# A change to a kernel

A Trainium2 kernel in Tile for eight cores. Each change is traced through the code before it is run; then its result is given, and at the end why.

## The inputs

From the reference program:

~~~python
kernel_name = 'mk_xattn_ffn_d1_seqx_r2_be86ed'
~~~

The reference program's inputs, by name, type and shape, before any split over the cores:

~~~text
x: bfloat16 [2, 2048, 512]
ctx_1024: bfloat16 [2, 77, 512]
mask_Bx1x1xS2_ff1: bfloat16 [2, 1, 1, 77]
L0_xattn_wq: bfloat16 [512, 512]
L0_xattn_bq: bfloat16 [512]
L0_xattn_wk: bfloat16 [512, 512]
L0_xattn_bk: bfloat16 [512]
L0_xattn_wv: bfloat16 [512, 512]
L0_xattn_bv: bfloat16 [512]
L0_xattn_wo: bfloat16 [512, 512]
L0_xattn_bo: bfloat16 [512]
L0_ffn_w_q: bfloat16 [512, 2048]
L0_ffn_bn_gamma: bfloat16 [2048]
L0_ffn_bn_beta: bfloat16 [2048]
L0_ffn_keys: bfloat16 [8, 128, 2, 128]
L0_ffn_down_embed: bfloat16 [16384, 512]
L0_ffn_up_embed: bfloat16 [16384, 512]
~~~

## The kernel

This version passes the check below.

~~~python
import concourse.bass as bass
import concourse.tile as tile
from concourse import mybir
F32 = mybir.dt.float32
F32R = mybir.dt.float32r
BF = mybir.dt.bfloat16
U16 = mybir.dt.uint16
U32 = mybir.dt.uint32
ALU = mybir.AluOpType
ACT = mybir.ActivationFunctionType
AX = mybir.AxisListType
GROUPS = [list(range(8))]
def input_shard_spec():
    return {
        "x": ("core_a", ("core_b", "hbm"), None),
        "ctx_1024": ("core_a", None, None),
        "mask_Bx1x1xS2_ff1": ("core_a", None, None, None),
    }
def kernel(tc, ins, outs):
    nc = tc.nc
    x_d = ins["x"][0]
    ctx_d = ins["ctx_1024"][0]
    mask_d = ins["mask_Bx1x1xS2_ff1"]
    wd_d, wu_d = ins["L0_ffn_down_embed"], ins["L0_ffn_up_embed"]
    out = outs[0]
    NT, H, S2 = 4, 16, 77
    ND = 256
    from contextlib import ExitStack
    with ExitStack() as st:
        cp = st.enter_context(tc.sbuf_pool(name="const", bufs=1))
        wk = st.enter_context(tc.sbuf_pool(name="work", bufs=2))
        ps = st.enter_context(tc.psum_pool(name="ps", bufs=1))
        big = st.enter_context(tc.sbuf_pool(name="big", bufs=1))
        class At:
            def __init__(self, start, end):
                self.o, self.end = start, end
            def tile(self, shape, dt, name, **kw):
                n = 1
                for v in shape[1:]:
                    n *= v
                n = -(-n * {BF: 2, U16: 2}.get(dt, 4) // 32) * 32
                t = big.tile(shape, dt, name=name, tag=name, offset=self.o)
                self.o += n
                assert self.o <= self.end, (name, self.o, self.end)
                return t
        GEND = 128 * ND * 2
        SOFF = GEND + 32 * 4 * ND * 2
        XOFF = SOFF + 3 * 4096
        HEND = XOFF
        ap = At(GEND, GEND + 28672)
        sa = At(SOFF, HEND)
        def over(shape, dt, name, offset):
            return big.tile(shape, dt, name=name, tag=name, offset=offset)
        QOFF, KOFF = 32768, GEND + 28672
        cnt = [0, 0]
        def psA(shape, dt=F32):
            cnt[0] += 1
            if cnt[0] % 5 < 3:
                return ps.tile(shape, dt, name="psA", tag="psA", bufs=3)
            return ps.tile(shape, dt, name="psG", tag="psG", bufs=2)
        def psB(shape, dt=F32):
            return ps.tile(shape, dt, name="psB", tag="psB", bufs=2)
        nc.scalar.preload_act_table_set("natural_log_exp_and_others")
        x_sb = over([128, NT, 512], BF, "x_sb", XOFF)
        xv = x_d.rearrange("(j p) d -> p j d", p=128)
        nc.sync.dma_start(out=x_sb[:, 0:2, :], in_=xv[:, 0:2, :])
        ctx_sb = ap.tile([S2, 512], BF, name="ctx_sb")
        nc.scalar.dma_start(out=ctx_sb[:], in_=ctx_d)
        nc.sync.dma_start(out=x_sb[:, 2:4, :], in_=xv[:, 2:4, :])
        early = ExitStack()
        ep = early.enter_context(tc.sbuf_pool(name="early", bufs=1))
        dn_own = ep.tile([128, 16, 512], BF, name="dn_own")
        dT_own = over([128, 16, 4, 128], BF, "dT_own", SOFF - 16384)
        wqf = over([128, 4, 2048], F32R, "wqf", 0)
        W = {}
        rzo = ap.o
        for n in ("wk", "wq", "wv", "wo"):
            W[n] = ap.tile([128, 4, 512], BF, name=n)
        def loadw(n, e):
            e.dma_start(out=W[n][:], in_=ins["L0_xattn_" + n].rearrange("(k p) e -> p k e", p=128))
        loadw("wk", nc.scalar)
        loadw("wq", nc.sync)
        pid = nc.sync.partition_id()
        for i in range(4):
            nc.sync.dma_start(out=dn_own[:, 4 * i:4 * i + 4, :], in_=wd_d[bass.ds(pid * 2048 + 512 * i, 512), :].rearrange("(i p) d -> p i d", p=128))
        loadw("wv", nc.sync)
        loadw("wo", nc.sync)
        rows = ap.tile([40, 128], BF, name="rows")
        nc.gpsimd.dma_start(out=rows[32:36, :], in_=ins["L0_xattn_bq"].rearrange("(e p) -> e p", p=128))
        nc.gpsimd.dma_start(out=rows[36:40, :], in_=ins["L0_xattn_bk"].rearrange("(e p) -> e p", p=128))
        nc.gpsimd.dma_start(out=rows[0:16, :], in_=ins["L0_ffn_bn_gamma"].rearrange("(e p) -> e p", p=128))
        nc.gpsimd.dma_start(out=rows[16:32, :], in_=ins["L0_ffn_bn_beta"].rearrange("(e p) -> e p", p=128))
        brow = ap.tile([1, 2, 512], BF, name="brow")
        mrep = ap.tile([128, S2], BF, name="mrep")
        nc.scalar.dma_start(out=mrep[:], in_=mask_d[0, 0, 0, :].partition_broadcast(128))
        mcol = ap.tile([S2, 1], BF, name="mcol")
        with nc.allow_non_contiguous_dma("mask column"):
            nc.scalar.dma_start(out=mcol[:], in_=mask_d[0, 0, 0, :].unsqueeze(1))
        nc.scalar.dma_start(out=brow[:, 0, :], in_=ins["L0_xattn_bv"][None, :])
        nc.scalar.dma_start(out=brow[:, 1, :], in_=ins["L0_xattn_bo"][None, :])
        wqb = over([128, 4, 2048], BF, "wqb", QOFF)
        wq_v = ins["L0_ffn_w_q"].rearrange("(k p) e -> p k e", p=128)
        for k in range(4):
            nc.sync.dma_start(out=wqb[:, k, :], in_=wq_v[:, k, :])
        keys_sb = ep.tile([128, 8, 256], BF, name="keys_sb")
        nc.sync.dma_start(out=keys_sb[:], in_=ins["L0_ffn_keys"].rearrange("h k p d -> k h (p d)"))
        ident = cp.tile([128, 128], BF, name="ident")
        nc.gpsimd.memset(ident[:], 1.0)
        nc.gpsimd.affine_select(out=ident[:], in_=ident[:], pattern=[[-1, 128]], compare_op=ALU.is_equal, fill=0.0, base=0, channel_multiplier=1)
        ones = cp.tile([128, 128], BF, name="ones")
        nc.vector.memset(ones[:], 1.0)
        epst = cp.tile([128, 1], F32, name="epst")
        nc.vector.memset(epst[:], 1e-5)
        iota8 = cp.tile([128, 8, 8], BF, name="iota8")
        nc.gpsimd.iota(iota8[:], pattern=[[1, 8], [0, 8]], base=0, channel_multiplier=0, allow_small_or_imprecise_dtypes=True)
        nm = ap.tile([128, NT, 128], BF, name="nm")
        nc.gpsimd.memset(nm[:], 0.0)
        identf = cp.tile([128, 128], F32, name="identf")
        nc.gpsimd.tensor_copy(identf[:], ident[:])
        selc = ap.tile([128, 4], F32, name="selc")
        nc.vector.tensor_reduce(selc[:], ident[:].rearrange("p (q g) -> p g q", g=32)[:, 0:4, :], axis=AX.X, op=ALU.add)
        sel = ap.tile([128, 4, S2], BF, name="sel")
        nc.vector.tensor_copy(sel[:], selc[:].unsqueeze(2).to_broadcast([128, 4, S2]))
        ENG = mybir.EngineType
        ms = ExitStack()
        ms.enter_context(tc.manual_schedule(engines={ENG.PE, ENG.DVE, ENG.Activation}))
        def ln_stats(mv, j, xin):
            st6 = wk.tile([128, 6], F32, name="st6", bufs=4)
            nc.vector.bn_stats(st6[:], xin)
            nc.vector.bn_aggr(mv[:, j, :], st6[:])
        def ln_rstd(rs, mv):
            nc.scalar.activation(rs, mv, ACT.Ln, bias=epst[:])
            nc.scalar.activation(rs, rs, ACT.Exp, scale=-0.5)
        def psX(hf, shape, dt=F32):
            if hf:
                return ps.tile(shape, dt, name="psG", tag="psG", bufs=2)
            return ps.tile(shape, dt, name="psA", tag="psA", bufs=3)
        SC = 32.0 ** -0.5
        colT = cp.tile([128, 40], F32, name="colT")
        mv1 = ap.tile([128, NT, 2], F32, name="mv1")
        rs1 = ap.tile([128, NT], F32, name="rs1")
        xnT = over([128, 4, 512], BF, "xnT", KOFF + 16384)
        qT = ep.tile([128, 4, 512], BF, name="qT")
        mb = ap.tile([128, S2], BF, name="mb")
        mcb = ap.tile([S2, 1], BF, name="mcb")
        mcf = ap.tile([S2, 1], F32, name="mcf")
        ctxT = ap.tile([128, 4, S2], BF, name="ctxT")
        kT = ap.tile([128, 4, S2], BF, name="kT")
        v_sb = ap.tile([S2, 512], BF, name="v_sb")
        nmT = ap.tile([128, 512], BF, name="nmT")
        aT = over([S2, 2, 4, 4, 256], BF, "aT", QOFF + 16384)
        cT = sa.tile([128, 4, 512], BF, name="cT")
        x1 = cp.tile([128, NT, 512], BF, name="x1")
        x2g = cp.tile([128, 2, 512], BF, name="x2g")
        x2T = ep.tile([128, 4, 512], F32R, name="x2T")
        x2Tb = cp.tile([128, 4, ND], BF, name="x2Tb")
        mv2 = cp.tile([128, NT, 2], F32, name="mv2")
        rs2 = cp.tile([128, NT], F32, name="rs2")
        xns = {}
        def xn(j):
            xns[j] = sa.tile([128, 512], BF, name="xn%d" % j)
            nc.vector.tensor_scalar(xns[j][:], x_sb[:, j, :], mv1[:, j, 0:1], rs1[:, j:j + 1], ALU.subtract, ALU.mult)
        def xnt(j, copy):
            pt = psB([128, 4, 128], BF)
            for k in range(4):
                nc.tensor.transpose(pt[:, k, :], xns[j][:, k * 128:(k + 1) * 128], ident[:])
            copy(xnT[:, :, j * 128:(j + 1) * 128], pt[:])
        def qhalf(hf, mm, dve):
            cs = slice(256 * hf, 256 * hf + 256)
            pq = psX(hf, [128, 2, 256])
            for m in range(2):
                for k in range(4):
                    nc.tensor.matmul(pq[:, m, :], W["wq"][:, k, (2 * mm + m) * 128:(2 * mm + m + 1) * 128], xnT[:, k, cs], start=(k == 0), stop=(k == 3))
            for m in range(2):
                c = 32 + 2 * mm + m
                if m and dve:
                    nc.vector.tensor_scalar(qT[:, 2 * mm + m, cs], pq[:, m, :], SC, colT[:, c:c + 1], ALU.mult, ALU.add)
                else:
                    nc.scalar.activation(qT[:, 2 * mm + m, cs], pq[:, m, :], ACT.Identity, scale=SC, bias=colT[:, c:c + 1])
        def rowmax(j, q):
            pq = psX(j // 2, [128, 4, S2])
            r = slice(32 * q, 32 * q + 32)
            nc.tensor.matmul(pq[:], ones[32 * q:32 * q + 1, :], mb[32 * q:32 * q + 1, :].unsqueeze(1).to_broadcast([1, 4, S2]), start=True, stop=False)
            for g in range(4):
                nc.tensor.matmul(pq[:, g, :], qT[r, g, j * 128:(j + 1) * 128], kT[r, g, :], start=False, stop=(g == 3))
            nc.vector.tensor_reduce(nm[:, j, 32 * q:32 * q + 4], pq[:], axis=AX.X, op=ALU.max, negate=True)
        def nmt(j):
            pt = psB([128, 128], BF)
            nc.tensor.transpose(pt[:], nm[:, j, :], ident[:])
            nc.scalar.copy(nmT[:, j * 128:(j + 1) * 128], pt[:])
        def exps(hf, gp_, q):
            cs = slice(256 * hf, 256 * hf + 256)
            r = slice(32 * q, 32 * q + 32)
            pq = psX(hf, [S2, 2, 256])
            for g in range(2):
                nc.tensor.matmul(pq[:, g, :], kT[r, 2 * gp_ + g, :], qT[r, 2 * gp_ + g, cs], start=True, stop=False)
                nc.tensor.matmul(pq[:, g, :], sel[r, 2 * gp_ + g, :], nmT[r, cs], start=False, stop=True)
            nc.scalar.activation(aT[:, hf, q, 2 * gp_:2 * gp_ + 2, :], pq[:], ACT.Exp, bias=mcf[:])
        def context(hf, gp_):
            cs = slice(256 * hf, 256 * hf + 256)
            pz, pc = psB([128, 2, 256]), psB([128, 2, 256])
            for q in range(4):
                nc.tensor.matmul(pz[32 * q:32 * q + 32, :, :], ones[:S2, :32], aT[:, hf, q, 2 * gp_:2 * gp_ + 2, :], start=True, stop=True)
            rz = over([128, 2, 256], F32, "rz%d%d" % (hf, gp_), rzo + 2048 * (2 * hf + gp_))
            nc.scalar.activation(rz[:], pz[:], ACT.Ln)
            nc.scalar.activation(rz[:], rz[:], ACT.Exp, scale=-1.0)
            for q in range(4):
                for g in range(2):
                    h = 4 * (2 * gp_ + g) + q
                    nc.tensor.matmul(pc[32 * q:32 * q + 32, g, :], v_sb[:, h * 32:h * 32 + 32], aT[:, hf, q, 2 * gp_ + g, :], start=True, stop=True)
            nc.vector.tensor_tensor(cT[:, 2 * gp_:2 * gp_ + 2, cs], pc[:], rz[:], ALU.mult)
        pos, x2fs = {}, {}
        def xres(j):
            pos[j] = psX(j // 2, [128, 512])
            nc.tensor.matmul(pos[j][:], ident[:], x_sb[:, j, :], start=True, stop=False)
            nc.tensor.matmul(pos[j][:], ones[0:1, :], brow[:, 1, :], start=False, stop=False)
        def xwo(j):
            for k in range(4):
                nc.tensor.matmul(pos[j][:], cT[:, k, j * 128:(j + 1) * 128], W["wo"][:, k, :], start=False, stop=(k == 3))
            ln_stats(mv2, j, pos[j][:])
            ln_rstd(rs2[:, j:j + 1], mv2[:, j, 1:2])
        def x2norm(j):
            x2fs[j] = over([128, 512], F32, "x2f%d" % j, rzo + 2048 * j)
            nc.vector.tensor_scalar(x2fs[j][:], pos[j][:], mv2[:, j, 0:1], rs2[:, j:j + 1], ALU.subtract, ALU.mult)
        def x2t(j, copy):
            pt = psB([128, 4, 128])
            for k in range(4):
                nc.tensor.transpose(pt[:, k, :], x2fs[j][:, k * 128:(k + 1) * 128], identf[:])
            copy(x2T[:, :, j * 128:(j + 1) * 128], pt[:])
        dT_all = nc.dram_tensor("dT_all", [4, 8, 128, 2048], BF)
        def downT(i, copy):
            pt = ps.tile([128, 2, 4, 128], BF, name="acc", tag="acc", bufs=1)
            for ii in range(2):
                for k in range(4):
                    nc.tensor.transpose(pt[:, ii, k, :], dn_own[:, 2 * i + ii, k * 128:(k + 1) * 128], ident[:])
            copy(dT_own[:, 2 * i:2 * i + 2, :, :], pt[:])
        def send_dT(cc, sem, i, n):
            c, f = i // 4, (i % 4) * 512
            cc.remote_dma_broadcast_einops(dT_all[c][:, :, f:f + 512 * n], dT_own[:, i:i + n, :, :].rearrange("p i k e -> p (i k e)"), remote_sem=sem, repeat="R p f -> S R p f")
            return lambda: cc.wait_inc(sem, 16, acquire=[dT_all[c][:, :, f:f + 512 * n]])
        keysT = over([128, 16, 128], F32R, "keysT", KOFF)
        def keyst(p, hh):
            pt = psB([128, 4, 128], BF)
            for h in range(4):
                nc.tensor.transpose(pt[:, h, :], keys_sb[:, hh * 4 + h, p * 128:(p + 1) * 128], ident[:])
            nc.vector.tensor_copy(keysT[:, p * 8 + hh * 4:p * 8 + hh * 4 + 4, :], pt[:])
        V, A = nc.vector.tensor_copy, nc.scalar.copy
        def warm(n):
            pw = ps.tile([128, 4, 128], F32, name="acc", tag="acc", bufs=1)
            for _ in range(n):
                nc.tensor.matmul(pw[:], ones[:], ones[:].unsqueeze(1).to_broadcast([128, 4, 128]), start=True, stop=True)
        for j in range(4):
            ln_stats(mv1, j, x_sb[:, j, :])
            if j % 2:
                ln_rstd(rs1[:, j - 1:j + 1], mv1[:, j - 1:j + 1, 1])
        nc.vector.tensor_scalar(mb[:], mrep[:], 1.0, 1.0e9, ALU.subtract, ALU.mult)
        xn(0)
        xn(1)
        warm(17)
        pg = psB([128, 40], BF)
        nc.tensor.transpose(pg[:], rows[:], ident[:40, :40])
        pt = psB([128, 4, S2 + 1], BF)
        for k in range(4):
            nc.tensor.transpose(pt[:, k, :S2], ctx_sb[:, k * 128:(k + 1) * 128], ident[:S2, :S2])
        nc.vector.tensor_copy(colT[:], pg[:])
        nc.vector.tensor_copy(ctxT[:], pt[:, :, :S2])
        nc.vector.tensor_scalar(colT[:, 32:36], colT[:, 32:36], SC, None, ALU.mult)
        xnt(0, A)
        xnt(1, V)
        xn(2)
        xn(3)
        pk = ps.tile([128, 4, S2], F32, name="acc", tag="acc", bufs=1)
        for m in range(4):
            for k in range(4):
                nc.tensor.matmul(pk[:, m, :], W["wk"][:, k, m * 128:(m + 1) * 128], ctxT[:, k, :], start=(k == 0), stop=(k == 3))
        for m in range(4):
            nc.vector.tensor_scalar(kT[:, m, :], pk[:, m, :], colT[:, 36 + m:37 + m], None, ALU.add)
        qhalf(0, 0, True)
        qhalf(0, 1, True)
        xnt(2, A)
        xnt(3, A)
        nc.vector.tensor_scalar(mcb[:], mcol[:], 1.0, 1.0e9, ALU.subtract, ALU.mult)
        nc.vector.tensor_copy(mcf[:], mcb[:])
        pv = psB([S2, 512])
        for q in range(4):
            rowmax(0, q)
            nc.tensor.matmul(pv[:], ctxT[:, q, :], W["wv"][:, q, :], start=(q == 0), stop=False)
        nc.tensor.matmul(pv[:], ones[0:1, :S2], brow[:, 0, :], start=False, stop=True)
        nc.scalar.copy(v_sb[:], pv[:])
        qhalf(1, 0, False)
        nmt(0)
        for q in range(4):
            rowmax(1, q)
        qhalf(1, 1, False)
        nmt(1)
        with tc.collective(replica_groups=GROUPS, shared_outs=[dT_all[c] for c in range(4)], sems=8, stream="dT") as cc:
            arr = []
            def down(i, copy):
                downT(i, copy)
                arr.append(send_dT(cc, cc.sems[i], 2 * i, 2))
            down(0, A)
            for q in range(4):
                exps(0, 0, q)
                rowmax(2, q)
            for q in range(4):
                exps(0, 1, q)
                if q == 0:
                    nmt(2)
                rowmax(3, q)
            down(1, V)
            nmt(3)
            context(0, 0)
            for q in range(4):
                exps(1, 0, q)
            context(0, 1)
            down(2, V)
            for q in range(4):
                exps(1, 1, q)
            xres(0)
            xres(1)
            down(3, V)
            xwo(0)
            xwo(1)
            down(4, V)
            context(1, 0)
            x2norm(0)
            x2norm(1)
            context(1, 1)
            down(5, V)
            x2t(0, A)
            x2t(1, V)
            for j in (0, 1):
                nc.scalar.copy(x1[:, j, :], pos[j][:])
            xres(2)
            xres(3)
            xwo(2)
            xwo(3)
            down(6, V)
            x2norm(2)
            x2norm(3)
            x2t(2, A)
            x2t(3, V)
            down(7, A)
            for i in range(4):
                keyst(i // 2, i % 2)
            for j in (2, 3):
                nc.scalar.copy(x1[:, j, :], pos[j][:])
            nc.scalar.copy(x2g[:, 0, :], x2fs[0][:])
            nc.scalar.copy(x2g[:, 1, :], x2fs[1][:])
            for w in arr:
                w()
        for k in range(4):
            nc.gpsimd.tensor_copy(wqf[:, k, :], wqb[:, k, :])
        q2 = big.tile([128, 16, 512], F32R, name="q2", tag="q2", offset=QOFF)
        bnA = cp.tile([128, 16], F32, name="bnA")
        bcol = cp.tile([128, 16], F32R, name="bcol")
        halves = [list(range(4)) + list(range(8, 12)), list(range(4, 8)) + list(range(12, 16))]
        allsts = []
        def bn(hh):
            av = allsts[hh][:].rearrange("p r (e o s) -> p e r o s", o=2, s=3)
            tm = wk.tile([128, 8, 8, 2], F32, name="tm", bufs=1)
            s1 = wk.tile([128, 8], F32, name="s1")
            s2 = wk.tile([128, 8], F32, name="s2")
            s3 = wk.tile([128, 8], F32, name="s3")
            mm = wk.tile([128, 8], F32, name="mm")
            yy = wk.tile([128, 8], F32, name="yy")
            iy = wk.tile([128, 8], U32, name="iy")
            nc.vector.tensor_reduce(s1[:], av[:, :, :, :, 1], axis=AX.XY, op=ALU.add)
            nc.vector.tensor_tensor(tm[:], av[:, :, :, :, 1], av[:, :, :, :, 1], ALU.mult)
            nc.vector.tensor_reduce(s3[:], av[:, :, :, :, 2], axis=AX.XY, op=ALU.add)
            nc.vector.tensor_reduce(s2[:], tm[:], axis=AX.XY, op=ALU.add)
            nc.vector.tensor_scalar(s1[:], s1[:], 1.0 / 16, None, ALU.mult)
            nc.vector.scalar_tensor_tensor(s2[:], s2[:], 256.0, s3[:], ALU.mult, ALU.add)
            nc.vector.tensor_tensor(mm[:], s1[:], s1[:], ALU.mult)
            nc.vector.scalar_tensor_tensor(s2[:], s2[:], 1.0 / 4096, mm[:], ALU.mult, ALU.subtract)
            nc.vector.tensor_scalar(s2[:], s2[:], 0.0, 1e-5, ALU.max, ALU.add)
            if hh == 0:
                nc.scalar.activation(yy[:], s2[:], ACT.Ln)
                nc.scalar.activation(yy[:], yy[:], ACT.Exp, scale=-0.5)
            else:
                nc.vector.tensor_scalar(iy[:], s2[:].bitcast(U32), 1, None, ALU.logical_shift_right)
                nc.vector.tensor_scalar(yy[:].bitcast(U32), iy[:], -1.0, float(0x5F3759DF), ALU.mult, ALU.add)
                for _ in range(3):
                    nc.vector.tensor_tensor(mm[:], yy[:], yy[:], ALU.mult)
                    nc.vector.scalar_tensor_tensor(mm[:], mm[:], -0.5, s2[:], ALU.mult, ALU.mult)
                    nc.vector.scalar_tensor_tensor(yy[:], mm[:], 1.5, yy[:], ALU.add, ALU.mult)
            def cols(t):
                return t.rearrange("p (a b h) -> p a b h", a=2, b=2)[:, :, hh, :]
            y2, m2 = yy[:].rearrange("p (a h) -> p a h", a=2), s1[:].rearrange("p (a h) -> p a h", a=2)
            nc.vector.tensor_tensor(cols(bnA[:]), y2, cols(colT[:, 0:16]), ALU.mult)
            nc.vector.tensor_tensor(mm[:].rearrange("p (a h) -> p a h", a=2), m2, cols(bnA[:]), ALU.mult)
            nc.vector.tensor_tensor(cols(bcol[:]), cols(colT[:, 16:32]), mm[:].rearrange("p (a h) -> p a h", a=2), ALU.subtract)
        ks = over([128, 16, 128], F32R, "ks", KOFF + 8192)
        def norm(hh):
            for i, e in enumerate(halves[hh]):
                if i % 2:
                    nc.scalar.activation(ks[:, e, :], keysT[:, e, :], ACT.Identity, scale=bnA[:, e:e + 1])
                else:
                    nc.vector.tensor_scalar(ks[:, e, :], keysT[:, e, :], bnA[:, e:e + 1], None, ALU.mult)
        for hh in range(2):
            stats = cp.tile([128, 8, 6], F32, name="stats%d" % hh)
            allst = over([128, 8, 48], F32, "allst%d" % hh, XOFF + 1536 * hh)
            allsts.append(allst)
            for i, e in enumerate(halves[hh]):
                pq = psA([128, 512])
                for k in range(4):
                    nc.tensor.matmul(pq[:], wqf[:, k, e * 128:(e + 1) * 128], x2T[:, k, :], start=(k == 0), stop=(k == 3))
                nc.vector.bn_stats(stats[:, i, :], pq[:])
                nc.scalar.copy(q2[:, e, :], pq[:])
                if hh and i == 4:
                    bn(0)
                    norm(0)
                    nc.vector.tensor_copy(x2Tb[:], x2T[:, :, 256:512])
            with tc.collective(replica_groups=GROUPS, shared_outs=[allst[:]], sems=1) as cc:
                (recv,) = cc.sems
                cc.remote_dma_broadcast_einops(allst[:], stats[:].rearrange("p e s -> p (e s)"), remote_sem=recv, repeat="R p f -> S p R f")
                cc.wait_inc(recv, 16, acquire=[allst[:]])
        idx_all = cp.tile([128, 2, 64], U32, name="idx_all")
        dups = [cp.tile([128, 3, 128], F32, name="dup%d" % j) for j in range(NT)]
        def sims(j, h0, nh, p):
            pq = ps.tile([128, nh, 128], F32, name="psA", tag="psA", bufs=3)
            e0 = p * 8 + h0
            for h in range(nh):
                e = e0 + h
                nc.tensor.matmul(pq[:, h, :], q2[:, e, j * 128:(j + 1) * 128], ks[:, e, :], start=True, stop=False)
                nc.tensor.matmul(pq[:, h, :], bcol[:, e:e + 1].to_broadcast([128, 128]), keysT[:, e, :], start=False, stop=True)
            return pq
        def maxes(pq, m8, i8, p, nh, off=0):
            for h in range(nh + 1):
                if h < nh:
                    nc.vector.max(m8[:, p, off + h, :], pq[:, h, :])
                if h:
                    nc.vector.max_index(i8[:, p, off + h - 1, :], m8[:, p, off + h - 1, :], pq[:, h - 1, :])
                yield (0.42 if 0 < h < nh else 0.21), 0
        def m8i8(nh):
            return wk.tile([128, 2, nh, 8], F32, name="m8"), wk.tile([128, 2, nh, 8], U16, name="i8")
        def decode(j, h0, nh, m8, i8):
            n8 = nh * 8
            sl = slice(h0 * 8, h0 * 8 + n8)
            asc = wk.tile([128, nh, 8, 8], F32, name="asc", bufs=1)
            nc.vector.tensor_tensor(asc[:], m8[:, 0].unsqueeze(3).to_broadcast([128, nh, 8, 8]),
                                    m8[:, 1].unsqueeze(2).to_broadcast([128, nh, 8, 8]), ALU.add)
            yield 0.07 * nh + 0.06, 0
            s8 = wk.tile([128, nh, 8], F32, name="s8")
            p8 = wk.tile([128, n8], U16, name="p8")
            if8 = wk.tile([128, 2 * nh, 8, 8], BF, name="if8", bufs=1)
            nc.scalar.copy(if8[:], i8[:].rearrange("p i h k -> p (i h) k").unsqueeze(3).to_broadcast([128, 2 * nh, 8, 8]))
            av = asc[:].rearrange("p h i j -> p h (i j)")
            for h in range(nh + 1):
                if h < nh:
                    nc.vector.max(s8[:, h, :], av[:, h, :])
                if h:
                    nc.vector.max_index(p8[:, h * 8 - 8:h * 8], s8[:, h - 1, :], av[:, h - 1, :])
                yield (0.29 if 0 < h < nh else 0.15), 0
            th = wk.tile([128, nh, 8], F32, name="th")
            nc.vector.tensor_tensor(th[:], s8[:], s8[:, :, 0:1].to_broadcast([128, nh, 8]), ALU.subtract)
            nc.scalar.activation(th[:], th[:], ACT.Tanh, scale=0.5)
            pij = wk.tile([128, 2, n8], U16, name="pij")
            nc.vector.tensor_scalar(pij[:, 0, :], p8[:], 3, None, ALU.logical_shift_right)
            nc.vector.tensor_scalar(pij[:, 1, :], p8[:], 7, None, ALU.bitwise_and)
            yield 0.5, 0
            pf = wk.tile([128, 2 * nh, 8], BF, name="pf", bufs=1)
            nc.vector.tensor_copy(pf[:], pij[:].rearrange("p i (h s) -> p (i h) s", s=8))
            eq = wk.tile([128, 2 * nh, 8, 8], BF, name="eq", bufs=1)
            nc.vector.tensor_tensor(eq[:], pf[:].unsqueeze(2).to_broadcast([128, 2 * nh, 8, 8]),
                                    iota8[:].unsqueeze(1).to_broadcast([128, 2 * nh, 8, 8]), ALU.is_equal)
            yield 0.07 * nh + 0.2, 0
            nc.vector.tensor_tensor(eq[:], eq[:], if8[:], ALU.mult)
            yield 0.07 * nh + 0.08, 0
            nc.vector.tensor_tensor(eq[:, :, 0:4], eq[:, :, 0:4], eq[:, :, 4:8], ALU.add)
            yield 0.035 * nh + 0.08, 0
            nc.vector.tensor_tensor(eq[:, :, 0:2], eq[:, :, 0:2], eq[:, :, 2:4], ALU.add)
            yield 0.02 * nh + 0.08, 0
            dp = dups[j]
            nc.vector.tensor_tensor(dp[:, 0:2, sl].rearrange("p i (h s) -> p i h s", s=8),
                                    eq[:, :, 0].rearrange("p (i h) s -> p i h s", i=2), eq[:, :, 1].rearrange("p (i h) s -> p i h s", i=2), ALU.add)
            yield 0.02 * nh + 0.08, 0
            if j < 2:
                nc.vector.scalar_tensor_tensor(idx_all[:, j, sl], dp[:, 0, sl], 128.0, dp[:, 1, sl], ALU.mult, ALU.add)
            yield 0.12, 0
            return th
        def softmax(j, h0, nh, th):
            sl = slice(h0 * 8, h0 * 8 + nh * 8)
            t3 = wk.tile([128, nh, 8], F32, name="t3")
            nc.vector.tensor_scalar(t3[:], th[:], -1.0, 1.0, ALU.mult, ALU.add)
            nc.vector.reciprocal(t3[:], t3[:])
            yield 0.06 * nh + 0.2, 0
            nc.vector.scalar_tensor_tensor(th[:], th[:], 1.0, t3[:], ALU.add, ALU.mult)
            ssum = wk.tile([128, nh], F32, name="ssum")
            nc.vector.tensor_reduce(ssum[:], th[:], axis=AX.X, op=ALU.add)
            nc.vector.reciprocal(ssum[:], ssum[:])
            yield 0.4, 0
            nc.vector.tensor_tensor(dups[j][:, 2, sl].rearrange("p (h k) -> p h k", k=8), th[:], ssum[:].unsqueeze(2).to_broadcast([128, nh, 8]), ALU.mult)
            yield 0.15, 0
        def topk0(h0, nh):
            m8, i8 = m8i8(nh)
            for p in range(2):
                yield from maxes(sims(0, h0, nh, p), m8, i8, p, nh)
            return (yield from decode(0, h0, nh, m8, i8))
        def run(gen):
            while True:
                try:
                    next(gen)
                except StopIteration as e:
                    return e.value
        th0 = run(topk0(0, 1))
        ms.close()
        early.close()
        gp = st.enter_context(tc.sbuf_pool(name="gath", bufs=4))
        oh = st.enter_context(tc.sbuf_pool(name="oneh", bufs=2))
        o_sb = over([128, NT, 512], BF, "o_sb", XOFF)
        iotaM = cp.tile([128, 128, 8], BF, name="iotaM")
        nc.gpsimd.iota(iotaM[:], pattern=[[1, 128], [0, 8]], base=0, channel_multiplier=0, allow_small_or_imprecise_dtypes=True)
        GA = over([128, 2, 128, 64], BF, "GA", 0)
        GB = []
        def gblock(b):
            if b < 2:
                return GA[:, b]
            if not GB:
                GB.append(over([128, 2, 128, 64], BF, "GB", 32768))
            return GB[0][:, b - 2]
        GS = 8
        NG = 16
        acc = {}
        def group(g):
            a = g // 8
            return g % 8 * GS, idx_all[:, a, :], dups[a][:, 2, :], x2g[:, a, :], a, g % 8 == 0, g % 8 == 7
        gds, gus, hvs, avs, dgs = {}, {}, {}, {}, {}
        def gather(n):
            g, k = n // 16, n % 16
            s0, idx = group(g)[:2]
            if k < 8:
                t = gp.tile([128, 512], BF, name="gd", bufs=6)
                src = wd_d
                gds[n] = t
            else:
                t = gp.tile([128, 512], BF, name="gu", bufs=10)
                src = wu_d
                gus[n] = t
            c = s0 + k % 8
            nc.gpsimd.indirect_dma_start(out=t[:], out_offset=None, in_=src[:, :], in_offset=bass.IndirectOffsetOnAxis(ap=idx[:, c:c + 1], axis=0))
        scrs = {}
        def dot(n):
            g, k = n // 16, n % 16
            if k == 0:
                hvs[g] = wk.tile([128, GS], F32, name="hv")
            scr = gp.tile([128, 512], BF, name="scr", bufs=3)
            scrs[n] = scr
            nc.vector.tensor_tensor(scr[:], gds.pop(n)[:], group(g)[3], ALU.mult)
        def dsum(n):
            g, k = n // 16, n % 16
            scr = scrs.pop(n)
            nc.scalar.activation(scr[:], scr[:], ACT.Identity, accum_out=hvs[g][:, k:k + 1])
        def dot1(n):
            g, k = n // 16, n % 16
            if k == 0:
                hvs[g] = wk.tile([128, GS], F32, name="hv")
            scr = gp.tile([128, 512], BF, name="scr", bufs=3)
            nc.vector.scalar_tensor_tensor(scr[:], gds.pop(n)[:], 1.0, group(g)[3], ALU.mult, ALU.mult, accum_out=hvs[g][:, k:k + 1])
        def act_g(g):
            avs[g] = wk.tile([128, GS], F32, name="av_")
            nc.scalar.activation(avs[g][:], hvs[g][:], ACT.Gelu_apprx_tanh)
        def av_g(g):
            s0, _, gates = group(g)[:3]
            nc.vector.tensor_tensor(avs[g][:], avs[g][:], gates[:, s0:s0 + GS], ALU.mult)
        def diag(g, k):
            dg = gp.tile([128, 128], BF, name="dg", bufs=5)
            if gate_done[0] or not sims_done[0] or k % 4 == 3:
                nc.scalar.activation(dg[:], ident[:], ACT.Identity, scale=avs[g][:, k:k + 1])
            else:
                nc.vector.tensor_scalar(dg[:], ident[:], avs[g][:, k:k + 1], None, ALU.mult)
                clock["d"] += 0.16
            dgs[g, k] = dg
        def mm_up(g, k):
            _, _, _, _, a, first, last = group(g)
            if first and k == 0:
                acc[a] = ps.tile([128, 512], F32, name="acc", tag="acc", bufs=1)
            nc.tensor.matmul(acc[a][:], dgs.pop((g, k))[:], gus.pop(16 * g + 8 + k)[:], start=(first and k == 0), stop=(last and k == 7))
            if last and k == 7:
                nc.vector.tensor_tensor(o_sb[:, a, :], acc[a][:], x1[:, a, :], ALU.add)
                send(a)
        odr = [nc.dram_tensor("odr%d" % j, [8, 128, 512], BF) for j in range(2)]
        up_done = [False]
        def send(j):
            if up_done[0]:
                every = over([128, 8, 512], BF, "every%d" % j, 8192 * j)
                dst, pat = every[:], "R p f -> S p R f"
            else:
                dst, pat = odr[j][:, :, :], "R p f -> S R p f"
            with tc.collective(replica_groups=GROUPS, shared_outs=[dst], sems=1, stream="out") as cc:
                (recv,) = cc.sems
                cc.remote_dma_broadcast_einops(dst, o_sb[:, j, :], remote_sem=recv, repeat=pat)
                cc.wait_inc(recv, 16, acquire=[dst])
            for a in range(2):
                ov = out[a].rearrange("(r j p) d -> j r p d", j=NT, p=128)[j]
                if up_done[0]:
                    (nc.scalar if a else nc.sync).dma_start(out=ov.rearrange("r p d -> p r d"), in_=dst[:, a * 4:a * 4 + 4, :])
                else:
                    nc.sync.dma_start(out=ov, in_=dst[a * 4:a * 4 + 4])
        def picksT(j, nt):
            dp = dups[j]
            nc.vector.tensor_copy(dp[:, :, 64:128], dp[:, :, 0:64])
            pt = ps.tile([128, 3, 128], F32, name="psG", tag="psG", bufs=2)
            for i in range(3):
                nc.tensor.transpose(pt[:, i, :], dp[:, i, :], identf[:])
            yield 0.2, 0.5
            S = oh.tile([128, 3, 64], BF, name="S", bufs=3)
            yield 0, 0
            yield 0, 0
            n = nt // 64
            for a in range(2):
                r = slice(64 * a, 64 * a + 64)
                nc.vector.tensor_copy(S[r, :, :32 * n].rearrange("p i (u t) -> p i u t", t=32),
                                      pt[r, :, :nt].rearrange("p i (u a t) -> p i u a t", a=2, t=32)[:, :, :, a, :])
            yield 0.5, 0
            return [(S, 32 * u) for u in range(n)]
        def onehots(S, p0):
            U = oh.tile([128, 128, 8], BF, name="U", bufs=3)
            V = oh.tile([128, 128, 8], BF, name="V", bufs=3)
            bc = [S[:, i, p0:p0 + 8].unsqueeze(1).to_broadcast([128, 128, 8]) for i in range(3)]
            nc.vector.tensor_tensor(V[:], iotaM[:], bc[1], ALU.is_equal)
            yield 0.63, 0
            nc.vector.tensor_tensor(U[:], iotaM[:], bc[0], ALU.is_equal)
            yield 0.63, 0
            nc.vector.tensor_tensor(V[:], V[:], bc[2], ALU.mult)
            yield 0.63, 0
            return U, V
        def gmm(UV, q, b, t):
            U, V = UV
            tag = "psA" if q else "psG"
            pgs = [ps.tile([128, 4, 128], F32, name=tag, tag=tag, bufs=3 if q else 2) for a in range(2)]
            for p in range(4):
                for a in range(2):
                    r = slice(64 * a, 64 * a + 64)
                    nc.tensor.matmul(pgs[a][:, p, :], V[r, :, 4 * q + p], U[r, :, 4 * q + p], start=True, stop=True)
            for a in range(2):
                ta = t + a * 32 + 4 * q
                nc.scalar.copy(gblock(b)[:, :, ta:ta + 4].rearrange("p x t -> p t x"), pgs[a][:])
        def gates(jobs):
            pend = None
            for S, o, b in jobs:
                for p0 in range(0, 32, 8):
                    UV = yield from onehots(S, o + p0)
                    if pend:
                        for q in range(2):
                            gmm(pend[0], q, *pend[1:])
                            yield 0, 0.9
                    pend = (UV, b, p0)
            for q in range(2):
                gmm(pend[0], q, *pend[1:])
                yield 0, 0.9
        def dve_led():
            late = [softmax(0, 0, 1, th0)]
            def weave(gen):
                n = 0
                while True:
                    try:
                        v = next(gen)
                    except StopIteration as e:
                        return e.value
                    yield v
                    n += 1
                    if n > 3 and late:
                        w = next(late[0], None)
                        if w is None:
                            late.pop(0)
                        else:
                            yield w
            th = yield from weave(topk0(1, 3))
            late.append(softmax(0, 1, 3, th))
            def bn1():
                bn(1)
                norm(1)
                yield 4.5, 0
            yield from weave(bn1())
            halfs = [(0, 4, p) for p in range(2)] + [(j, h0, p) for j in (2, 1, 3) for p in range(2) for h0 in (0, 4)]
            j, h0, p = halfs[0]
            nxt = sims(j, h0, 4, p)
            yield 0, 0.5
            Ss = []
            def finish(j, h0, nh, th):
                yield from softmax(j, h0, nh, th)
                if j > 1:
                    us = yield from picksT(j, 128)
                    us = [(S, o, 2 * j - 4 + u) for u, (S, o) in enumerate(us)]
                    if j == 2:
                        late.append(gates(us))
                    else:
                        Ss.extend(us)
            for i, (j, h0, p) in enumerate(halfs):
                pq = nxt
                if i + 1 < len(halfs):
                    j1, h1, p1 = halfs[i + 1]
                    nxt = sims(j1, h1, 4, p1)
                    if i + 2 == len(halfs):
                        sims_done[0] = True
                nh = 8 if j else 4
                if p == 0 and (h0 == 0 or j == 0):
                    m8, i8 = m8i8(nh)
                yield 0, 0.5
                yield from weave(maxes(pq, m8, i8, p, 4, h0 if j else 0))
                if p == 1 and h0 == 4:
                    h = 0 if j else 4
                    th = yield from weave(decode(j, h, nh, m8, i8))
                    late.append(finish(j, h, nh, th))
            while late:
                yield from late.pop(0)
            yield from gates(Ss)
        chunks = [(c, r) for c in range(4) for r in range(8)]
        Hc = {}
        gate_done, sims_done, gathered = [False], [False], [False]
        ns = [0]
        def stream(name):
            ns[0] += 1
            return over([128, 4, 512], BF, "%s%d" % (name, ns[0]), SOFF + 4096 * (ns[0] % 3))
        def hidden(i):
            c, r = chunks[i]
            dT = stream("dT")
            nc.sync.dma_start(out=dT[:].rearrange("p i e -> p (i e)"), in_=dT_all[c, r])
            slot = i if i < 14 else i + 8 if i < 24 else i - 10
            h = Hc[i] = over([128, 4, ND], BF, "H%d" % i, GEND + slot * 4 * ND * 2)
            for il in range(4):
                ph = psB([128, ND])
                for k in range(4):
                    nc.tensor.matmul(ph[:], dT[:, il, k * 128:(k + 1) * 128], x2Tb[:, k, :], start=(k == 0), stop=(k == 3))
                nc.scalar.activation(h[:, il, :], ph[:], ACT.Gelu_apprx_tanh)
                yield 0.55
        accs = []
        def upload(i):
            c, r = chunks[i]
            up = stream("up")
            ix0 = r * 16 + c * 4
            nc.sync.dma_start(out=up[:], in_=wu_d[ix0 * 128:(ix0 + 4) * 128, :].rearrange("(i p) d -> p i d", p=128))
            return up
        def gated(i):
            c, r = chunks[i]
            ix0 = r * 16 + c * 4
            hv = Hc[i][:].rearrange("p i (b t) -> p i b t", t=64)
            for Gx, b, n in ((GA, 0, 2), (GB[0], 2, 2)):
                nc.vector.tensor_tensor(hv[:, :, b:b + n, :], hv[:, :, b:b + n, :], Gx[:, :, ix0:ix0 + 4, :].rearrange("p b i t -> p i b t"), ALU.mult)
        def pe_led():
            for i in range(32):
                while i >= 24 and not sims_done[0]:
                    yield None
                yield from hidden(i)
            while not gate_done[0]:
                yield None
            accs.extend(ps.tile([128, ND], F32, name="psA", tag="psA", bufs=3) for m in range(3))
            accs.append(ps.tile([128, ND], F32, name="psG", tag="psG", bufs=2))
            gated(0)
            for i in range(32):
                if i + 1 < 32:
                    gated(i + 1)
                up = upload(i)
                for il in range(4):
                    for m in range(4):
                        nc.tensor.matmul(accs[m][:], up[:, il, m * 128:(m + 1) * 128], Hc[i][:, il, :], start=(i == 0 and il == 0), stop=(i == 31 and il == 3))
                    yield 0.55
            up_done[0] = True
            while not gathered[0]:
                yield None
            oT = over([128, 4, ND], F32, "oT", 40960)
            for m in range(4):
                (nc.vector.tensor_copy if m % 2 else nc.scalar.copy)(oT[:, m, :], accs[m][:])
            for j in (2, 3):
                pt = psB([128, 4, 128])
                for m in range(4):
                    nc.tensor.transpose(pt[:, m, :], oT[:, m, (j - 2) * 128:(j - 1) * 128], identf[:])
                nc.vector.tensor_tensor(o_sb[:, j, :], pt[:].rearrange("p m d -> p (m d)"), x1[:, j, :], ALU.add)
                send(j)
                yield 1.0
        ENG = mybir.EngineType
        with tc.manual_schedule(engines={ENG.PE, ENG.DVE, ENG.Activation, ENG.Pool}):
            dq, pq_ = dve_led(), pe_led()
            clock = {"d": 0.0, "p": -6.0}
            events = {}
            t = 0.0
            def fill(t):
                while True:
                    moved = False
                    if clock["d"] < t and not gate_done[0]:
                        v = next(dq, None)
                        if v is None:
                            gate_done[0] = True
                        else:
                            clock["d"] = clock["d"] + v[0]
                            clock["p"] += v[1]
                        moved = True
                    if clock["p"] < t:
                        v = next(pq_, "end")
                        if v is None or v == "end":
                            clock["p"] = max(clock["p"], t)
                        else:
                            clock["p"] += v
                        moved = True
                    if not moved:
                        return
            def at(n, fn, *a):
                events.setdefault(n, []).append((fn, a))
            for n in range(16 * NG):
                g, k = n // 16, n % 16
                if k < 8:
                    at(n + 3, dot, n)
                if k == 7:
                    at(n + 6, act_g, g)
                    at(n + 8, av_g, g)
                    for kk in range(8):
                        at(n + 10 + kk, diag, g, kk)
                        at(n + 12 + kk, mm_up, g, kk)
            fill(0.0)
            for n in range(16 * NG + 24):
                if n < 16 * NG:
                    gather(n)
                else:
                    gathered[0] = True
                for fn, a in events.pop(n, ()):
                    if fn is dot and gate_done[0]:
                        fn = dot1
                    elif fn is dot:
                        at(n + 2, dsum, *a)
                    fn(*a)
                    clock["d"] += {dot: 0.4, dot1: 0.66, av_g: 0.1}.get(fn, 0)
                    clock["p"] += {mm_up: 0.26}.get(fn, 0)
                t += 0.96
                clock["d"] = max(clock["d"], t - 3)
                clock["p"] = max(clock["p"], t - 3)
                fill(t)
            fill(1e9)
~~~

## The check

Each version is built for the chip and then run in the instruction-level simulator with its race detector on. The run must end, and the outputs must be finite and agree with the reference within bounds. A version can fail by a data race, a semaphore race, a deadlock, NaN or inf, wrong values, a read of memory that it has not written, or a refusal by the build. The simulator fills memory that was never written with NaN and refuses most reads of bytes that still belong to an earlier tile. Tile gives a tile its slot at its first write; tiles of one tag take their slots in the order in which the code first writes them, while other ready work may be reordered; a deadlock over slots is found when the kernel is built.

## Change 1, to the kernel above

~~~diff
--- before.py
+++ after.py
@@ -527,32 +527,32 @@
             return g % 8 * GS, idx_all[:, a, :], dups[a][:, 2, :], x2g[:, a, :], a, g % 8 == 0, g % 8 == 7
         gds, gus, hvs, avs, dgs = {}, {}, {}, {}, {}
         def gather(n):
-            g, k = n // 16, n % 16
-            s0, idx = group(g)[:2]
-            if k < 8:
-                t = gp.tile([128, 512], BF, name="gd", bufs=6)
+            up, i = n
+            s0, idx = group(i // 8)[:2]
+            if not up:
+                t = gp.tile([128, 512], BF, name="gd", bufs=8)
                 src = wd_d
-                gds[n] = t
+                gds[i] = t
             else:
-                t = gp.tile([128, 512], BF, name="gu", bufs=10)
+                t = gp.tile([128, 512], BF, name="gu", bufs=8)
                 src = wu_d
-                gus[n] = t
-            c = s0 + k % 8
+                gus[i] = t
+            c = s0 + i % 8
             nc.gpsimd.indirect_dma_start(out=t[:], out_offset=None, in_=src[:, :], in_offset=bass.IndirectOffsetOnAxis(ap=idx[:, c:c + 1], axis=0))
         scrs = {}
         def dot(n):
-            g, k = n // 16, n % 16
+            g, k = n // 8, n % 8
             if k == 0:
                 hvs[g] = wk.tile([128, GS], F32, name="hv")
             scr = gp.tile([128, 512], BF, name="scr", bufs=3)
             scrs[n] = scr
             nc.vector.tensor_tensor(scr[:], gds.pop(n)[:], group(g)[3], ALU.mult)
         def dsum(n):
-            g, k = n // 16, n % 16
+            g, k = n // 8, n % 8
             scr = scrs.pop(n)
             nc.scalar.activation(scr[:], scr[:], ACT.Identity, accum_out=hvs[g][:, k:k + 1])
         def dot1(n):
-            g, k = n // 16, n % 16
+            g, k = n // 8, n % 8
             if k == 0:
                 hvs[g] = wk.tile([128, GS], F32, name="hv")
             scr = gp.tile([128, 512], BF, name="scr", bufs=3)
@@ -575,7 +575,7 @@
             _, _, _, _, a, first, last = group(g)
             if first and k == 0:
                 acc[a] = ps.tile([128, 512], F32, name="acc", tag="acc", bufs=1)
-            nc.tensor.matmul(acc[a][:], dgs.pop((g, k))[:], gus.pop(16 * g + 8 + k)[:], start=(first and k == 0), stop=(last and k == 7))
+            nc.tensor.matmul(acc[a][:], dgs.pop((g, k))[:], gus.pop(8 * g + k)[:], start=(first and k == 0), stop=(last and k == 7))
             if last and k == 7:
                 nc.vector.tensor_tensor(o_sb[:, a, :], acc[a][:], x1[:, a, :], ALU.add)
                 send(a)
@@ -797,20 +797,26 @@
                         return
             def at(n, fn, *a):
                 events.setdefault(n, []).append((fn, a))
-            for n in range(16 * NG):
-                g, k = n // 16, n % 16
-                if k < 8:
-                    at(n + 3, dot, n)
+            N = 8 * NG
+            seq = [(0, i) for i in range(8)]
+            for i in range(N):
+                seq += [(0, i + 8)] * (i + 8 < N) + [(1, i)]
+            pos = {u: n for n, u in enumerate(seq)}
+            for i in range(N):
+                at(pos[0, i] + 4, dot, i)
+                g, k = i // 8, i % 8
                 if k == 7:
-                    at(n + 6, act_g, g)
-                    at(n + 8, av_g, g)
+                    n = pos[0, i] + 7
+                    at(n, act_g, g)
+                    at(n + 2, av_g, g)
                     for kk in range(8):
-                        at(n + 10 + kk, diag, g, kk)
-                        at(n + 12 + kk, mm_up, g, kk)
+                        m = max(n + 3 + 2 * kk, pos[1, 8 * g + kk] + 3)
+                        at(m, diag, g, kk)
+                        at(m + 2, mm_up, g, kk)
             fill(0.0)
-            for n in range(16 * NG + 24):
-                if n < 16 * NG:
-                    gather(n)
+            for n in range(len(seq) + 32):
+                if n < len(seq):
+                    gather(seq[n])
                 else:
                     gathered[0] = True
                 for fn, a in events.pop(n, ()):
~~~

### Trace

1. Hunks in order.
   - `gather`: its argument becomes a pair `(up, i)`. Tag `gd` goes from 6 to 8 slots and `gu` from 10 to 8. The keys of `gds` and `gus` become the pick number i, and the column is `c = s0 + i % 8`.
   - `dot`, `dsum`, `dot1`: `n // 8, n % 8` replaces `n // 16, n % 16`. Tags `scr` and `hv` keep their slot counts.
   - `mm_up`: the key is `gus.pop(8 * g + k)`.
   - Driver: new names `N`, `seq` and `pos`, new step numbers for `dot`, `act_g`, `av_g`, `diag` and `mm_up`, and a loop of `len(seq) + 32` steps.

2. Names. `pos` is rebound in `kernel`'s scope, where `xres`, `xwo` and `x2norm` close over the old dictionary. Does any of them run after the rebinding? Their calls all stand in the first manual block, before `ms.close()`, so none does. `N` clashes with nothing. `up` in `gather` is local, and the `up` in `pe_led` is another function's local.

3. Sequence by hand. `seq` starts with (0,0)..(0,7). Trip i=0 appends (0,8),(1,0), and trip i=1 appends (0,9),(1,1). So pos[0,i]=i for i<8 and 2i-8 from 8 on. pos[1,i]=9+2i for i<120. The last eight trips append only (1,i), so pos[1,120]=248 and pos[1,127]=255. The length is 256.

4. `gd` slots. Down gather i+8 stands at step 2i+8. The reader of its predecessor, dot i, stands at i+4 for i<8 and at 2i-4 after that. The reader always comes first in code, so 8 slots suffice.

5. `gu` slots. For g=0, n=14, so diag is at 17+2k and mm_up at 19+2k. For g≥1, n=16g+13, so diag is at 16+2i and mm_up at 18+2i. Up gather i+8 stands at 25+2i, after its reader, for i<112. At the tail it stands at 136+i.
   - i=117: 253 against mm_up at 252, in order.
   - i=118: 254 against 254, and the gather is traced first within a step.
   - i=119: 255 against 256.

   Is this a cycle? Gathers 126 and 127 are the last gathers on Pool. mm_up 118 and 119 need gathers 118 and 119 and their `dg` tiles, all earlier. `send` of later rows waits on `gathered[0]`, which is set at step 256. Pool waits for PE and PE does not wait for those gathers, so no cycle appears.

6. Other tags.
   - `scr` (3 slots): in the first group dots stand at 4, 5, 6, 7, and dsum 0 is at 6, before dot 3 at 7. In order.
   - `dg` (5 slots): two steps apart, about two live.
   - `hv` (2 slots): dot 8 opens the second tile at step 12, act_g(0) is at 14, and the third tile opens at 28. Fits.
   - `av_` (2 slots): act_g(1) is at 29 while diag (0,7) is at 31. Two live, fits.
   - `acc` (1 slot): its last use for a=0 is at step 144, and the next first matmul is at 146.
   - The last mm_up is at 272, inside the 288 steps.

7. Now the indices. `gather` reads `idx_all[:, a, c:c+1]`. Columns 0..7 of row 0 are written by `run(topk0(0, 1))` before the driver. Columns 8..31 are written by `decode` of `topk0(1, 3)`, which is traced inside `fill` as `clock["d"]` allows. Column 8 is now read at step 8; the former order read it at n=16. Is the write traced before step 8? The last `fill` before that gather is the one ending step 7, with t = 8*0.96 = 7.68.

8. DVE clock needed to reach the `idx_all` line, adding the yields before it:
   - two `maxes` with nh=3: 0.21+0.42+0.42+0.21 = 1.26 each, 2.52 together;
   - the `softmax(0, 0, 1, th0)` that `weave` inserts after the fourth yield: 0.26+0.4+0.15 = 0.81;
   - `decode` with nh=3: 0.27; then 0.15+0.29+0.29+0.15 = 0.88; then 0.5, 0.41, 0.29, 0.185, 0.14, 0.14. Sum 2.815.

   The total is 6.145. The `scalar_tensor_tensor(idx_all[:, j, sl], ...)` runs on the `next` after that, which needs `clock["d"] < t`.

9. What else moves `clock["d"]`? Each dot adds 0.4, and `at(pos[0, i] + 4, dot, i)` puts dots 0..3 at steps 4, 5, 6 and 7. That is 1.6 by the `fill` of step 7. The clamp `max(clock["d"], t - 3)` does not act, because d is at least t after each fill. `diag` and `av_g` come later.

   So before the index write d = 6.145+1.6 = 7.745. At d=7.605 the generator still advances (7.605 < 7.68), traces the `dp` add and yields 0.14. Now 7.745 is not below 7.68, so `fill` stops one `next` short of the index write. The start value needs a check too: for `clock["d"]`, `fill(0.0)` tests 0.0 < 0.0, which is false, so nothing of `dve_led` is traced for free.

10. Step 8 then calls `gather((0, 8))`: `group(1)` gives s0=8, c=8, and the indirect DMA reads `idx_all[:, 0, 8:9]`. In code order no write of that column precedes it. Dependencies follow code order, so the later write becomes a write after this read and cannot rescue it. `idx_all` is a `const` tile with its own storage, and nothing else fills those bytes. The simulator's fill there is NaN bits, which taken as a U32 row number also lies far outside `wd_d`. Column 9 at step 10 is not affected: the fill at the end of step 8 has t=8.64 against d=8.145, so the write is traced there. One gather is enough.

11. `gates` for `av_g(0)` at step 16 come from the woven softmax, traced before the index write, so they are present.

12. Weighing. Slot counts, keys and event order hold, and the tail inversion of `gu` closes without a cycle. The certain fault is that the earlier down gather for pick 8 overtakes the trace of its index, by 0.065 on the model clock. That order is fixed at build time, so it holds on every schedule. The margin is narrow but the arithmetic is exact constants. The forecast is a read of unwritten index memory, or the out-of-bounds row that follows from it.

Verdict before the run: it reads memory that it has not written, or goes out of bounds (chance of passing: 7 in 100).

### Result

The version read memory that it had not written, or went out of bounds.

~~~text
concourse.bass_interp.WorkerFailure: Worker process crashed during simulation: 2 (exit code 1), 3 (exit code 1), 4 (exit code 1), 7 (exit code 1)
Worker 2 raised RuntimeError: Attempt to read data for sbuf tensor idx_all_1006 (id: 84) accessed memory that's uninitialized
(The other workers' errors are in this exception's `raised`, and on stderr.)
~~~

## Trying a fix

Steps 9 and 10 found it: the tensor `idx_all_1006` that worker 2 calls uninitialized is `idx_all`, read by `gather((0, 8))`. The index write must be traced before step 8; a start credit in `clock` supplies this and keeps the new gather order.

~~~diff
--- before.py
+++ after.py
@@ -773,5 +773,5 @@
         with tc.manual_schedule(engines={ENG.PE, ENG.DVE, ENG.Activation, ENG.Pool}):
             dq, pq_ = dve_led(), pe_led()
-            clock = {"d": 0.0, "p": -6.0}
+            clock = {"d": -1.0, "p": -6.0}
             events = {}
             t = 0.0
~~~

At the last `next` before the index write, `clock["d"]` is 6.145 - 1.0 + 1.2 = 6.345, below the 6.72 of the fill that ends step 6. Columns 32 and up of row 0, and row 1, are written far ahead of steps 56 and 120. The new risk is the shifted interleaving of engine orders, or a fault hidden in the `gu` tail; producers still precede consumers and the slot totals stay unchanged. Chance of passing: 86 in 100.

The patched version passed the check.

The run confirms that the credit of -1.0 traces the index write before the gather of column 8; it does not show that -1.0 is the least that serves, and nothing was run on a chip. The patch cures the fault and undoes no line of the change. It gives up the old start of the vector trace, which now runs 1.0 ahead. The order still hangs on cost constants: the fill of step 6 already traces the write, and counted at the last fill before step 8 the slack is 7.68 - 6.745 = 0.935. A wait in `gather` until the index is traced would be the sturdier place.

## Why change 1 failed

A read depends only on writes traced before it, so a write that `fill` traces after the gather is ordered behind the read and cannot supply it. The rule comes from the code and the message. Before the change the 16-step groups protected these lines: column 8 was first read at n = 16, well after the write. On a chip (not run) whatever bytes that column holds would serve as row numbers.

The trace in hindsight. The forecast before the first run was right and reached the real cause. Steps 7 to 10 decided it, and the recount gives the same sums, sequence positions and slot steps. The remark in step 10 about rows outside `wd_d` was a guess about a follow-on; the message reports only the uninitialized read. The doubt in step 5 about up gathers 126 and 127 preceding their slots' last readers is settled: the patched version leaves `seq`, and so that tail, as the change wrote it, and passed.

To carry over. When a change moves a read earlier, or its write later, in a driver that traces producers by a model clock, sum the yields and added costs up to the line that makes the write, and compare with t at the last fill before the read.
